# A change to a kernel

A Trainium2 kernel in raw Bass. Each change is traced through the code before it is run; then its result is given, and at the end why.

## The inputs

From the reference program:

~~~python
kernel_name = 'mk_macaron_d1_jaxref_r8_966a44'
_drawn_inputs = setup_inputs
def setup_inputs(seed: int=0):
    np.random.seed(seed)
    _w = jnp.asarray
    def _L0_attn_setup():
        import jax, jax.numpy as jnp
        import numpy as np
        HIDDEN = 256
        KEY_DIM = 256
        NUM_HEADS = 16
        EPS = 1e-05
        def rms_norm(x, w, eps=EPS):
            ms = jnp.mean(x * x, axis=-1, keepdims=True)
            return x * jax.lax.rsqrt(ms + eps) * w
        key = jax.random.key(seed)
        ks = jax.random.split(key, 6)
        bound = 1.0 / np.sqrt(HIDDEN)
        x = jax.random.normal(ks[0], (2, 256, HIDDEN), dtype=jnp.float32)
        rms_w = jnp.ones((HIDDEN,), dtype=jnp.float32)
        Wq = jax.random.uniform(ks[1], (HIDDEN, KEY_DIM), jnp.float32, -bound, bound)
        Wk = jax.random.uniform(ks[2], (HIDDEN, KEY_DIM), jnp.float32, -bound, bound)
        Wv = jax.random.uniform(ks[3], (HIDDEN, KEY_DIM), jnp.float32, -bound, bound)
        Wo = jax.random.uniform(ks[4], (KEY_DIM, HIDDEN), jnp.float32, -bound, bound)
        return {'x': x, 'rms_w': rms_w, 'Wq': Wq, 'Wk': Wk, 'Wv': Wv, 'Wo': Wo}
    _L0_attn_in = _L0_attn_setup()
    def _L0_ffn_setup():
        import jax, jax.numpy as jnp
        import numpy as np
        B, S, D, FF, E = (4, 256, 256, 1024, 2)
        key = jax.random.key(seed)
        k0, k1, k2, k3, k4 = jax.random.split(key, 5)
        s = 0.02
        return {'hidden_states': jax.random.normal(k0, (B, S, D), jnp.float32), 'gate_w': jax.random.normal(k1, (E, D), jnp.float32) * s, 'w_gate': jax.random.normal(k2, (E, FF, D), jnp.float32) * s, 'w_up': jax.random.normal(k3, (E, FF, D), jnp.float32) * s, 'w_down': jax.random.normal(k4, (E, D, FF), jnp.float32) * s}
    _L0_ffn_in = _L0_ffn_setup()
    _d = {'L0_attn_x': _L0_attn_in['x'], 'L0_attn_rms_w': _L0_attn_in['rms_w'], 'L0_attn_Wq': _L0_attn_in['Wq'], 'L0_attn_Wk': _L0_attn_in['Wk'], 'L0_attn_Wv': _L0_attn_in['Wv'], 'L0_attn_Wo': _L0_attn_in['Wo'], 'L0_ffn_gate_w': _L0_ffn_in['gate_w'], 'L0_ffn_w_gate': _L0_ffn_in['w_gate'], 'L0_ffn_w_up': _L0_ffn_in['w_up'], 'L0_ffn_w_down': _L0_ffn_in['w_down']}
    _x0 = _d['L0_attn_x']
    _d['L0_attn_x'] = jax.random.normal(jax.random.fold_in(jax.random.key(seed), 1), (8, 512, 256), dtype=_x0.dtype)
    del _x0
    return _d
def setup_inputs(seed=0):
    import zlib
    import numpy as np
    out = dict(_drawn_inputs(seed))
    spreads = {'L0_attn_rms_w': (1.0, 0.6)}
    factors = {'L0_attn_Wq': 8.0,
     'L0_attn_Wk': 8.0,
     'L0_attn_Wv': 2.836,
     'L0_attn_Wo': 2.777,
     'L0_ffn_gate_w': 5.196,
     'L0_ffn_w_gate': 3.817,
     'L0_ffn_w_up': 3.774,
     'L0_ffn_w_down': 3.773}
    for name, (base, spread) in spreads.items():
        noise = np.random.default_rng([zlib.crc32(name.encode()), seed]).standard_normal(out[name].shape)
        drawn = base * np.exp(spread * noise) if base else spread * noise
        out[name] = jnp.asarray(drawn.astype(out[name].dtype))
    for name, factor in factors.items():
        out[name] = (out[name] * factor).astype(out[name].dtype)
    return out
~~~

## The kernel

This version passes the check below. Parts that the changes do not touch are left out, as marked.

~~~python
from contextlib import ExitStack
import concourse.bass as bass
from concourse import mybir
F32 = mybir.dt.float32
F32R = mybir.dt.float32r
BF16 = mybir.dt.bfloat16
F16 = mybir.dt.float16
I32 = mybir.dt.int32
ALU = mybir.AluOpType
ACT = mybir.ActivationFunctionType
AX = mybir.AxisListType
P = 128
B, S, D = 8, 512, 256
E, FF = 2, 1024
H = 16
HD = D // H
T = S // P
# ... lines 18 to 35 stand in the diff
DE = 2 * FB * D
XSCALE = 2.0**11
H_SCALE = 2.0**-54
PASSES = [[("first", 0)], [("first", 1)], [("first", 2), ("first", 3)], [("first", 4), ("first", 5)], [("second", 0)],
# ... lines 40 to 45 left out
for batches, slots in zip(PASSES, SLOTS):
    ITEM_AT.append(ITEM_AT[-1] + len(batches))
    SLOT_AT.append(SLOT_AT[-1] + slots)
UNITS = [(n, s, q) for n, slots in enumerate(SLOTS) for s in range(slots) for q in range(2)]
# ... lines 50 to 58 stand in the diff
FIRST_LATE = min(u for u in SPARE if UNITS[u][0] >= 2)
S_FILLS = [[(0, 3, 0)], [(1, 3, 0)], [(0, 2, 0), (0, 0, 384)], [(1, 2, 0), (1, 0, 384)], [(0, 1, 0), (1, 1, 256)]]
ST_FILLS = [[(0, 0, 0)], [(1, 0, 0)], [(0, 1, 0), (0, 3, 384)], [(1, 1, 0), (1, 3, 384)], [(0, 2, 0), (1, 2, 256)]]
KINDS = len(S_FILLS)
FILLS = KINDS * PAIRS
PARTS = B * GROUPS
PROJ = [("q", 0), ("k", 0), ("v", 0), ("v", 1), ("q", 1), ("k", 1)]
NP = len(PROJ)
GU_PIECES, DOWN_PIECES = 8, 4
PIECES = GU_PIECES + DOWN_PIECES + KB
UNIT_POINTS = 6
SLOT_POINTS = 2 * UNIT_POINTS
PASS_AT = [SLOT_POINTS * at for at in SLOT_AT[:4]] + [336, 396, 462, 522, 630, 738, 798, 865]
PART_AT = 115
PART_POINTS = 21
FILL_POINTS = PART_POINTS / 10
LEAD = 33
PAIR_LAG = 9
# ... lines 77 to 83 stand in the diff
SOFTMAX_AT = 31
PV_LAG = 3
OUT_AT = [122, 123.5, 125.5, 127.5]
# ... lines 87 to 89 left out
START_AT = {("l_stats", 0): -60, ("l_stats", 1): -59.9, ("l_rstd", 0): -59.8, ("l_norm", 0): -59.7,
# ... lines 91 to 97 stand in the diff
def master():
    plan = []
    def put(at, *stage):
        plan.append((at, len(plan), stage))
# ... lines 102 to 105 left out
        for kb in range(KB):
# ... lines 107 to 113 left out
    for k, (n, i, what, b) in enumerate(ITEMS):
# ... lines 115 to 117 left out
        at = PASS_AT[n] - LEAD - PAIR_LAG * (len(PASSES[n]) - 1 - i)
# ... lines 119 to 122 left out
        for stage, part, off in ROUTE_STEPS:
# ... lines 124 to 128 left out
    for w, at in enumerate(MAX_AT):
        put(at, "w_max", w)
    for k, at in enumerate(SCALE_AT):
# ... lines 132 to 135 left out
    for b in range(B):
        first = GROUPS * b
        norm = [("stats", b, 0), ("stats", b, 1), ("rstd", b), ("norm", b), ("transpose", b, "attn", 0),
                ("transpose", b, "attn", 1)]
        for where, stage in zip(NORM_AT, norm):
            put(part_at(first, where), *stage)
# ... lines 142 to 148 stand in the diff
    for p in range(PARTS):
        put(part_at(p, QK_IN_AT[p % GROUPS]), "qk_in", p)
        for f in range(FILLS):
            put(part_at(p, f * FILL_POINTS), "scores", p, f)
            at = part_at(p, SOFTMAX_AT + (f + 0.5) * FILL_POINTS)
# ... lines 154 to 164 left out
        self.eng, self.sem, self.n = eng, sem, 0
# ... lines 166 to 169 left out
def macaron(nc, x, rms_w, gate_w, w_gate, w_up, w_down, w_attn, out):
    with ExitStack() as ctx:
        def sb(name, shape, dt):
            return ctx.enter_context(nc.sbuf_tensor(name, shape, dt))
        def bank(name):
            return ctx.enter_context(nc.psum_tensor(name, [P, S], F32))
        def sem(name):
            return ctx.enter_context(nc.semaphore(name))
# ... lines 178 to 183 left out
        x_buf = [sb(f"x_buf{n}", [P, T, D], F32) for n in range(XBUFS)]
        o_buf = sb("o_buf", [P, T, D], F32)
# ... lines 186 to 190 left out
        xt_hi = sb("xt_hi", [P, KB, S], F32R)
        xt_lo = sb("xt_lo", [P, KB, S], F32R)
# ... lines 193 to 207 stand in the diff
        ones = sb("ones", [P, P], BF16)
        ident16 = sb("ident16", [P, P], BF16)
# ... lines 210 to 212 left out
        rms_col = sb("rms_col", [P, KB], F32)
# ... lines 214 to 219 left out
        minus_mean = sb("minus_mean", [P, T], F32)
# ... lines 221 to 229 stand in the diff
        l_mean_var = sb("l_mean_var", [P, T, 2], F32)
# ... lines 231 to 242 left out
        place = [sb(f"place{n}", [P, T], I32) for n in range(ROUTES)]
# ... lines 244 to 263 stand in the diff
        small_in, x_in, x_out = sem("small_in"), sems("x_in", B), sems("x_out", B)
        max_saved, max_in = sem("max_saved"), sem("max_in")
        qk_saved, qk_loaded = sems("qk_saved", HALVES), sems("qk_loaded", GROUPS)
        zeroed, scattered, xt_loaded = sems("zeroed", 2), sem("scattered"), sem("xt_loaded")
        y_saved, gathered = sems("y_saved", 2), sem("gathered")
        const_ready, ones_ready, diff_ready = sem("const_ready"), sem("ones_ready"), sem("diff_ready")
        zero_ready, v_ones_ready = sem("zero_ready"), sem("v_ones_ready")
        w_sum_done, w_max_done, w_top_done, w_two_done, w_scale_done = (
            sem("w_sum_done"), sem("w_max_done"), sem("w_top_done"), sem("w_two_done"), sem("w_scale_done"))
        w_two_out = sem("w_two_out")
        w_hi_done, w_ready = sem("w_hi_done"), sem("w_ready")
        l_stats, l_rstd, l_xn, l_hi, l_lo = sem("l_stats"), sem("l_rstd"), sem("l_xn"), sem("l_hi"), sem("l_lo")
        l_dlogit, l_exp, l_prefix, l_pos = sem("l_dlogit"), sem("l_exp"), sem("l_prefix"), sem("l_pos")
        stats_done, rstd_done, res_scale_done = sem("stats_done"), sem("rstd_done"), sem("res_scale_done")
        xn_ready = sem("xn_ready")
        t_done, xt_hi_done, xt_lo_done = sem("t_done"), sem("xt_hi_done"), sem("xt_lo_done")
        g_done, u_done, tanh_done = sem("g_done"), sem("u_done"), sem("tanh_done")
# ... lines 281 to 291 stand in the diff
        def flat(ap):
            return ap.rearrange("p a b -> p (a b)")
# ... lines 294 to 297 left out
        raw, stage, split = [], [], []
        for e in range(E):
            for kind, w in ((0, w_gate), (1, w_up)):
# ... lines 301 to 307 stand in the diff
            for q in range(2):
# ... lines 309 to 313 left out
        for kb in range(KB):
# ... lines 315 to 321 left out
        sets = {st[1:3]: n for n, st in enumerate([st for st in order if st[0] == "transpose" and st[3] == 0])}
        free, last = {}, None
        for st in order:
# ... lines 325 to 331 stand in the diff
                        "w_scale": lambda k: (w_scale_done, k + 1)}[st[0]](*st[1:])
# ... lines 333 to 340 left out
        def up_bank(u):
            return ps_st if u in SPARE else ps_u
# ... lines 343 to 348 stand in the diff
        @block.sync
        def _(sp):
            def batch_view(ap, b):
                return ap[b].rearrange("(i p) d -> p i d", p=P)
            sp.dma_start(x_of(0)[:], batch_view(x, 0)).then_inc(x_in[0], 16)
# ... lines 354 to 358 left out
            for w in range(PIECES):
                sp.dma_start(stage[w], raw[w]).then_inc(w_in[w], 16)
                if w == GU_PIECES // 2 - 1:
                    sp.wait_ge(zero_ready, 1)
                    zero(0, range(SLOTS[0]))
                elif w == GU_PIECES + DOWN_PIECES - 1:
                    sp.dma_start(x_of(1)[:], batch_view(x, 1)).then_inc(x_in[1], 16)
            for st in order:
# ... lines 367 to 376 stand in the diff
                    sp.wait_ge(scattered, 64 * ITEM_AT[n + 1])
                    if n >= 2:
                        sp.wait_ge(u_done, 2 * SLOT_AT[n - 1])
                    sp.dma_start_transpose(x_t_of(n), x_sorted[n % 2][0:P * SLOTS[n], :]).then_inc(xt_loaded, 16)
# ... lines 381 to 383 left out
                elif what == "x_update" and ITEMS[st[1]][2] == "second":
                    k = st[1]
# ... lines 386 to 396 stand in the diff
                    p = st[1]
                    b, r = p // GROUPS, p % GROUPS
# ... lines 399 to 424 stand in the diff
        def _(pool):
            link = Links(pool, pool_link)
# ... lines 427 to 440 left out
            link(pool.affine_select(out=mask_s[:], in_=mask_s[:], compare_op=ALU.is_ge,
# ... lines 442 to 448 stand in the diff
                what = st[0]
# ... lines 450 to 493 left out
                elif what == "rstd":
# ... lines 495 to 501 left out
                    pool.tensor_tensor(shifts[:, 1], scales[:, 1], minus_mean[:], ALU.mult).then_inc(rstd_done, 1)
                    link(pool.tensor_tensor(scales[:, 0], tmp_pool[:, 0], minus_half[:], ALU.pow))
                    pool.tensor_tensor(shifts[:, 0], scales[:, 0], minus_mean[:], ALU.mult)
                    pool.tensor_scalar(res_scale[:], scales[:, 0], 1.0, None,
# ... lines 506 to 514 stand in the diff
                    for c in (slice(0, S // 2), slice(S // 2, S)):
                        pool.tensor_tensor(h_lo[:, u % 2, c], hid[:, u % 2, c], h_hi[:, u % 2, c],
                                           ALU.subtract).then_inc(h_lo_done, 1)
# ... lines 518 to 523 left out
        def _(act):
            for st in order:
                what = st[0]
                if what == "w_max" and st[1] >= GU_PIECES:
                    w = st[1]
                    act.wait_ge(w_in[w], 16)
                    if w > GU_PIECES:
                        act.wait_ge(w_sum_done, w - GU_PIECES)
                    act.activation(flat(hid[:]), stage[w], ACT.Abs,
                                   accum_out=w_max[:, w:w + 1]).then_inc(w_sum_done, 1)
# ... lines 534 to 545 stand in the diff
                    if n:
# ... lines 547 to 591 left out
                elif what == "norm":
# ... lines 593 to 599 stand in the diff
                        ins = act.activation(xn[:, i, :], x_of(b)[:, i, :], ACT.Identity,
                                             bias=shifts[:, 1, i:i + 1], scale=scales[:, 1, i:i + 1])
                    ins.then_inc(xn_ready, 1)
                elif what == "transpose":
# ... lines 604 to 608 left out
                    scale = rms_col[:, kb:kb + 1] if kind == "attn" else 1.0
                    act.activation(xt_hi[:, kb, :], ps_m[:], ACT.Copy, scale=scale).then_inc(xt_hi_done, 1)
                elif what == "proj":
# ... lines 612 to 614 left out
                    if kind == "v":
# ... lines 616 to 619 left out
                        act.activation(v_parts[b % 2][:, 2 * g:2 * g + 2, :, 0:HD],
                                       ps_m[:].rearrange("p (i h d) -> p i h d", i=2, h=H),
                                       ACT.Copy).then_inc(part1_done, 1)
                    else:
                        if g:
                            act.wait_ge(qk_saved[0], 32 * (b + 1))
# ... lines 626 to 658 stand in the diff
            dve.wait_ge(small_in, 32)
            dve.tensor_tensor(w_diff[:], o_buf[:, 0, :], o_buf[:, 1, :], ALU.subtract).then_inc(diff_ready, 1)
            dve.wait_ge(diff_ready, 1)
            for st in order:
                what = st[0]
                if what == "w_max" and st[1] < GU_PIECES:
                    w = st[1]
                    dve.wait_ge(w_in[w], 16)
                    ins = dve.tensor_reduce(w_max[:, w:w + 1], stage[w], AX.X, ALU.max, apply_absolute_value=True)
                    if w == GU_PIECES - 1:
                        link(ins)
# ... lines 670 to 682 stand in the diff
                    dve.tensor_copy(w_two16[:], w_two[:].bitcast(F32)).then_inc(w_two_done, 1)
                    dve.wait_ge(w_two_out, k + 1)
                    ins = dve.tensor_copy(w_scale[:, k], ps_m[:, 0:2])
                    if k == 0:
                        link(ins)
                        dve.tensor_scalar(y_scale[:], w_scale[:, 0, 0:1], w_scale[:, 0, 0:1], H_SCALE * 2.0**24,
                                          ALU.mult, ALU.mult)
                        ins = dve.tensor_scalar(g_scale[:], w_scale[:, 0, 1:2], 0.5 / XSCALE, None, ALU.mult)
# ... lines 691 to 698 stand in the diff
                    dve.wait_ge(w_hi_done, w + 1)
                    if w < GU_PIECES + DOWN_PIECES:
                        ins = dve.scalar_tensor_tensor(out=split[w][1], in0=stage[w],
# ... lines 702 to 708 stand in the diff
                    kind, b = ITEMS[n][2:]
# ... lines 710 to 806 left out
                elif what == "proj":
                    b, m = st[1:]
# ... lines 809 to 838 stand in the diff
                    h = 2 * (f // KINDS)
                    if f % KINDS == KINDS - 1:
                        ins = dve.tensor_reduce(row_min[:, p % 2, h:h + 2, 1], ps_s[:].rearrange("p (h n) -> p h n", h=2),
                                                AX.X, ALU.min)
                    else:
                        for hh, i, at in S_FILLS[f % KINDS]:
                            ins = dve.tensor_reduce(row_min[:, p % 2, h + hh, i:i + 1], ps_s[:, at:at + P * (i + 1)],
                                                    AX.X, ALU.min)
                    ins.then_inc(max_done, 1)
                elif what == "max_parts":
                    p = st[1]
                    dve.wait_ge(max_done, FILLS * (p + 1))
# ... lines 851 to 858 stand in the diff
                                      ALU.subtract).then_inc(max_parts_done, 1)
                elif what == "p_lo" and st[2] % KINDS < KINDS - 1:
                    f = FILLS * st[1] + st[2]
                    dve.wait_ge(exp_done, f + 1)
                    dve.tensor_tensor(p_lo[:, f % 4], p_f32[:, f % 3], p_hi[:, f % 4],
                                      ALU.subtract).then_inc(lo_done, 1)
                elif what == "o_norm":
                    p, r = st[1:]
                    b = p // GROUPS
                    pair = PAIRS * p + r
# ... lines 869 to 877 stand in the diff
                    dve.tensor_tensor(o_buf[:, :, at:at + 2 * HD].rearrange("p i (h d) -> p h i d", h=2), o_sum[:],
                                      recip[:].unsqueeze(3).to_broadcast([P, 2, T, HD]),
                                      ALU.mult).then_inc(o_normed, 1)
                elif what == "out_proj":
                    b, g = st[1:]
                    dve.wait_ge(wo_done, 2 * b + g + 1)
                    dve.tensor_tensor(flat(x_of(b)[:, 2 * g:2 * g + 2, :]), ps_m[:],
                                      flat(x_of(b)[:, 2 * g:2 * g + 2, :]), ALU.add).then_inc(x_c_ready, 1)
        @block.tensor
        def _(pe):
# ... lines 888 to 910 left out
            for st in order:
# ... lines 912 to 997 left out
                elif what == "proj":
# ... lines 999 to 1004 left out
                    if kind == "v":
                        for t in range(2):
                            cols = slice((2 * g + t) * P, (2 * g + t + 1) * P)
# ... lines 1008 to 1011 left out
                    else:
                        at = (WQ if kind == "q" else WK) + g * P
# ... lines 1014 to 1016 left out
                elif what == "scores":
                    p, f = st[1:]
                    if f == 0:
                        pe.wait_ge(qk_loaded[p % GROUPS], 192 * (p // GROUPS + 1))
                    if FILLS * p + f:
                        pe.wait_ge(max_done, FILLS * p + f)
                    else:
                        pe.wait_ge(gated, LAST_EARLY + 1)
# ... lines 1025 to 1031 stand in the diff
                    ins.then_inc(s_done, 1)
# ... lines 1033 to 1053 stand in the diff
                elif what == "pv":
                    p, f = st[1:]
                    b, n = p // GROUPS, FILLS * p + f
                    pe.wait_ge(*lo_of(n))
# ... lines 1058 to 1064 stand in the diff
                            for part in (p_hi, p_lo):
                                ins = pe.matmul(ps_o[n // KINDS % 2][:, hh, i, :],
                                                part[:, n % 4, at + (i - j) * P:at + (i - j + 1) * P],
                                                v_parts[b % 2][:, j, h, :],
# ... lines 1069 to 1071 left out
                elif what == "out_proj":
# ... lines 1073 to 1075 left out
                    for t in range(2):
                        i = 2 * g + t
                        cols = slice(i * P, (i + 1) * P)
# ... lines 1079 to 1083 left out
def kernel(L0_attn_x, L0_attn_rms_w, L0_attn_Wq, L0_attn_Wk, L0_attn_Wv, L0_attn_Wo, L0_ffn_gate_w,
# ... lines 1085 to 1092 left out
    attn = np.concatenate([np.asarray(w) for w in (L0_attn_Wq, L0_attn_Wk, L0_attn_Wv, L0_attn_Wo)], axis=1)
# ... lines 1094 to 1103 left out
    args = [nc.dram_tensor(n, a.shape, mybir.dt.from_np(a.dtype), kind="ExternalInput").ap()
            for n, a in arrays.items()]
    args.append(nc.dram_tensor("out", (B, S, D), F32, kind="ExternalOutput").ap())
# ... lines 1107 to 1109 left out
~~~

## The check

Each version is built for the chip and then run in the instruction-level simulator with its race detector on. The run must end, and the outputs must be finite and agree with the reference within bounds. A version can fail by a data race, a semaphore race, a deadlock, NaN or inf, wrong values, a read of memory that it has not written, or a refusal by the build. The simulator fills memory that was never written with NaN and refuses most reads of bytes that still belong to an earlier tile. The race detector takes semaphore waits and drains, with what follows from them, as order. Queue order serves between TensorE's matmuls and transposes, except in the row-tile case below; on another engine it does not order a compute instruction's write after an earlier compute instruction's read, whatever the distance. It also counts as data races, when nothing orders them, two engines on one PSUM bank and 32-partition quadrant, reads included; two matmuls from different row tiles of one tiling mode into one bank and quadrant; and two Pool instructions in which different Q7 cores both read or both write the same 16 partitions, the cores being counted from each operand's start partition. A wait on an engine's compute instruction covers its earlier compute instructions. Most reads of SBUF or PSUM bytes last written under another tensor's name are refused, padding included.

## Change 1, to the kernel above

~~~diff
--- before.py
+++ after.py
@@ -18,18 +18,20 @@
 KB = D // P
 FB = FF // P
 EPS = 1e-5
-QSCALE = -1.0 / 16.0
 HUGE = 3e38
-TWO_ONES = 1.0 + 0x3F80 / 2**23
-QPART = [0, 1, 2, 0, 1, 0]
-KPART = [0, 0, 0, 1, 1, 2]
+QPART = [0, 1, 0]
+KPART = [0, 0, 1]
 ROWS = HD * len(QPART)
-VW = 3 * HD + 1
+MAX_ROWS = 3
+HEAD_AT = P // 2
+VW = 2 * HD + 1
 HALVES = 2
 HH = H // HALVES
 GROUPS = 4
 HG = H // GROUPS
 PAIRS = HG // 2
+ATTN_EXP = 5
+MAX_SCALE = 2.0**15
 WQ, WK, WV, WO = 0, D, 2 * D, 3 * D
 QF = FB // 2
 WE = 2 * 2 * KB * FF
@@ -50,9 +52,9 @@
 MAX_SLOTS = max(SLOTS)
 PLACES = MAX_SLOTS * P
 MAX_COUNT = 2**10
-XBUFS = 6
+XBUFS = B
 ROUTES = 4
-ONES_UNIT = 19
+ONES_UNIT = 8
 SPARE = [u for u, (n, s, q) in enumerate(UNITS)
          if q == 1 and n in (0, 1, len(PASSES) - 1) and (n, s) != (1, SLOTS[1] - 1)]
 LAST_EARLY = max(u for u in SPARE if UNITS[u][0] < 2)
@@ -77,7 +79,7 @@
 NORM_AT = [-40, -39.5, -38.5, -36, -34, -32.4]
 RESIDUAL_AT = -33
 PROJ_AT = [-30.7, -28.2, -25.7, -23.2, -20.7, -18.2]
-REST_LAG = 1.7
+STORE_LAG = 1.0
 QK_IN_AT = [-22, -16, -14, -14]
 MAX_PARTS_AT = 21.5
 ROW_MAX_AT = 24
@@ -91,7 +93,7 @@
             ("l_split", 0): -59.6, ("l_dlogit", 0): -56.5, ("l_exp", 0): -56.4, ("l_prefix", 0): -55.9,
             ("l_pos", 0): -55.8, ("l_coef", 0): 20, ("l_scatter", 0): -55, ("l_load", 0): -54}
 MAX_AT = [-59, -58, -57, -56, -55, -54, -53, -52, -51.2, -51, -46.8, -46.6]
-SCALE_AT = [-50.5, 3.9]
+SCALE_AT = [-50.5, 3.9, 23]
 SPLIT_AT = [-50, -49, -48, -47, -46, 1.2, 2.2, 4, 5, 7, 13, 15, 26, 28]
 def part_at(p, point):
     return PART_AT + PART_POINTS * p + point
@@ -142,7 +144,7 @@
         put(part_at(first, RESIDUAL_AT), "residual", b)
         for m in range(NP):
             put(part_at(first, PROJ_AT[m]), "proj", b, m)
-            put(part_at(first, PROJ_AT[m] + REST_LAG), "proj_rest", b, m)
+            put(part_at(first, PROJ_AT[m] + STORE_LAG), "qk_store", b, m)
         out = [("transpose", b, "o", 0), ("transpose", b, "o", 1), ("out_proj", b, 0), ("out_proj", b, 1)]
         for where, stage in zip(OUT_AT, out):
             put(part_at(first, where), *stage)
@@ -193,15 +195,14 @@
         hid = sb("hid", [P, 2, S], F32)
         h_hi = sb("h_hi", [P, 2, S], F16)
         h_lo = sb("h_lo", [P, 2, S], BF16)
-        qt = sb("qt", [P, H, S], BF16)
-        kt = sb("kt", [P, H, S], BF16)
-        v_parts = [sb(f"v_parts{n}", [P, T, H, VW], BF16) for n in range(2)]
-        area = sb("area", [P, 12 * S], F32)
+        qt = sb("qt", [P, H // 2, S], F16)
+        kt = sb("kt", [P, H // 2, S], F16)
+        v_parts = [sb(f"v_parts{n}", [P, T, H, VW], F16) for n in range(2)]
+        area = sb("area", [P, 11 * S], F32)
         xn = area[:, 0:T * D].rearrange("p (i d) -> p i d", i=T)
-        rest = area[:, 0:2 * S].rearrange("p (r n) -> p r n", r=2)
-        qk_parts = area[:, 2 * S:5 * S].bitcast(BF16).rearrange("p (c r n) -> p c r n", c=2, r=3)
-        p_f32 = area[:, 5 * S:8 * S].rearrange("p (r n) -> p r n", r=3)
-        p_f16 = area[:, 8 * S:12 * S].bitcast(F16).rearrange("p (k r n) -> p k r n", k=2, r=4)
+        qk_parts = area[:, 2 * S:4 * S].bitcast(F16).rearrange("p (c r n) -> p c r n", c=2, r=2)
+        p_f32 = area[:, 4 * S:7 * S].rearrange("p (r n) -> p r n", r=3)
+        p_f16 = area[:, 7 * S:11 * S].bitcast(F16).rearrange("p (k r n) -> p k r n", k=2, r=4)
         p_hi, p_lo = p_f16[:, 0], p_f16[:, 1]
         ident = sb("ident", [P, P], F32)
         upper = sb("upper", [P, P], BF16)
@@ -221,9 +222,9 @@
         res_scale = sb("res_scale", [P, T], F32)
         tmp_pool = sb("tmp_pool", [P, 2, T], F32)
         row_min = sb("row_min", [P, 2, HG, T], F32)
-        max_parts = sb("max_parts", [P, 3, HG * T], BF16)
+        max_parts = sb("max_parts", [P, MAX_ROWS, HG * T], F16)
         max_rest = sb("max_rest", [P, HG * T], F32)
-        max_rows = sb("max_rows", [3 * HG * T, P], BF16)
+        max_rows = sb("max_rows", [MAX_ROWS * HG * T, P], F16)
         o_sum = sb("o_sum", [P, 2, T, HD], F32)
         recip = sb("recip", [P, 2, T], F32)
         l_bn6 = sb("l_bn6", [P, T, 6], F32)
@@ -244,20 +245,23 @@
         coef = [sb(f"coef{n}", [P, T], F32) for n in range(ROUTES)]
         low_count = [sb(f"low_count{n}", [1, 1], I32) for n in range(3)]
         w_max = sb("w_max", [P, GU_PIECES + DOWN_PIECES], F32)
-        w_max1 = sb("w_max1", [P, 2], F32)
+        w_max1 = sb("w_max1", [P, 3], F32)
+        wa_max = sb("wa_max", [P, KB], F32)
+        rms_abs = sb("rms_abs", [P, KB], F32)
         w_top = sb("w_top", [1, 1], F32)
         w_exp = sb("w_exp", [1, 2], I32)
         w_two = sb("w_two", [1, 2], I32)
         w_two16 = sb("w_two16", [1, 2], BF16)
-        w_scale = sb("w_scale", [P, 2, 2], F32)
+        w_scale = sb("w_scale", [P, 3, 2], F32)
         g_scale = sb("g_scale", [P, 1], F32)
         y_scale = sb("y_scale", [P, 1], F32)
+        s_scale = sb("s_scale", [P, 1], F32)
         ps_g, ps_u, ps_y = bank("ps_g"), bank("ps_u"), bank("ps_y")
         ps_s, ps_st, ps_m = bank("ps_s"), bank("ps_st"), bank("ps_m")
         ps_v = [bank(f"ps_v{n}") for n in range(2)]
         ps_o = [v[:, 0:2 * T * VW].rearrange("p (h i c) -> p h i c", h=2, i=T) for v in ps_v]
-        qk_scratch = nc.dram_tensor("qk_scratch", [2 * HALVES, 3, HH, HD, S], BF16, kind="Internal").ap()
-        max_scratch = nc.dram_tensor("max_scratch", [GROUPS, 3 * HG * T, P], BF16, kind="Internal").ap()
+        qk_scratch = nc.dram_tensor("qk_scratch", [2 * HALVES, 2, HH, HD, S], F16, kind="Internal").ap()
+        max_scratch = nc.dram_tensor("max_scratch", [GROUPS, MAX_ROWS * HG * T, P], F16, kind="Internal").ap()
         x_sorted = [nc.dram_tensor(f"x_sorted{n}", [PLACES, 2 * D], F16, kind="Internal").ap() for n in range(2)]
         y_sorted = [nc.dram_tensor(f"y_sorted{n}", [PLACES, D], F32, kind="Internal").ap() for n in range(2)]
         w_in = sems("w_in", PIECES)
@@ -281,11 +285,11 @@
         gated, h_done = sem("gated"), sem("h_done")
         h_hi_done, h_lo_done = sem("h_hi_done"), sem("h_lo_done")
         down_done, y_copied, x_updated = sem("down_done"), sem("y_copied"), sem("x_updated")
-        proj_done, part1_done, rest_done, part2_done, part3_done = (
-            sem("proj_done"), sem("part1_done"), sem("rest_done"), sem("part2_done"), sem("part3_done"))
+        proj_done, part1_done, part2_done = sem("proj_done"), sem("part1_done"), sem("part2_done")
         s_done, max_done, max_parts_done, mt_done, max_rows_done = (
             sem("s_done"), sem("max_done"), sem("max_parts_done"), sem("mt_done"), sem("max_rows_done"))
         st_done, exp_done, pv_done = sem("st_done"), sem("exp_done"), sem("pv_done")
+        s_scale_done = sem("s_scale_done")
         lo_done, lo_pool_done = sem("lo_done"), sem("lo_pool_done")
         o_summed, o_normed, wo_done, x_c_ready = sem("o_summed"), sem("o_normed"), sem("wo_done"), sem("x_c_ready")
         dve_link, pool_link = sem("dve_link"), sem("pool_link")
@@ -301,7 +305,10 @@
                 for kb in range(KB):
                     n = 2 * kind + kb
                     raw.append(w[:, e, kb, :])
-                    stage.append(flat((qt, kt)[e][:, 4 * n:4 * n + 4, :].bitcast(F32)))
+                    if e == 0:
+                        stage.append(flat((qt, kt)[kind][:, 4 * kb:4 * kb + 4, :].bitcast(F32)))
+                    else:
+                        stage.append(flat(x_buf[(2, 5, 6, 7)[n]][:]))
                     split.append([w16[:, e * WE + w_at(kind, part, kb, 0):e * WE + w_at(kind, part, kb, FF)]
                                   for part in range(2)])
         for e in range(E):
@@ -325,7 +332,7 @@
             if st[0] in ("transpose", "proj", "out_proj", "row_max", "l_prefix", "w_scale"):
                 free[st] = last
                 last = {"transpose": lambda b, kind, kb: (xt_lo_done, 2 * sets[b, kind] + kb + 1),
-                        "proj": lambda b, m: (rest_done, NP * b + m + 1),
+                        "proj": lambda b, m: (part2_done, NP * b + m + 1),
                         "out_proj": lambda b, g: (x_c_ready, 2 * b + g + 1),
                         "row_max": lambda p: (max_rows_done, p + 1),
                         "l_prefix": lambda k, part: (l_pos, k + 1),
@@ -343,6 +350,9 @@
         def bank_user(u):
             same = [v for v in range(max(u - 2, 0), u) if (v in SPARE) == (u in SPARE)]
             return same[-1] if same else None
+        def head(h, rows):
+            at = HEAD_AT * (h % 2)
+            return slice(at, at + rows), h // 2
         def x_t_of(n):
             return x_t[n % 2][:, 0:2 * KB * P * SLOTS[n]].rearrange("p (c t) -> p c t", c=2 * KB)
         block = ctx.enter_context(nc.Block())
@@ -367,10 +377,7 @@
                 what = st[0]
                 if what == "x_load":
                     b = st[1]
-                    if b >= XBUFS:
-                        sp.wait_ge(x_out[b - XBUFS], 16)
-                    elif b >= 3:
-                        sp.wait_ge(w_ready, PIECES)
+                    sp.wait_ge(w_ready, PIECES)
                     sp.dma_start(x_of(b)[:], batch_view(x, b)).then_inc(x_in[b], 16)
                 elif what == "l_load":
                     n = st[1]
@@ -386,11 +393,11 @@
                     b = ITEMS[k][3]
                     sp.wait_ge(x_updated, k + 1)
                     sp.dma_start(batch_view(out, b), x_of(b)[:]).then_inc(x_out[b], 16)
-                elif what == "proj_rest" and PROJ[st[2]][0] != "v":
+                elif what == "qk_store" and PROJ[st[2]][0] != "v":
                     b, m = st[1:]
                     kind, g = PROJ[m]
                     c = "qk".index(kind)
-                    sp.wait_ge(part3_done, NP * b + m + 1)
+                    sp.wait_ge(part2_done, NP * b + m + 1)
                     sp.dma_start(qk_scratch[2 * g + c].rearrange("r h d t -> (h d) r t"),
                                  qk_parts[:, c]).then_inc(qk_saved[g], 16)
                 elif what == "qk_in":
@@ -399,26 +406,29 @@
                     g = r * HALVES // GROUPS
                     sp.wait_ge(qk_saved[g], 32 * (b + 1))
                     if b == 0:
-                        sp.wait_ge(w_ready, PIECES)
+                        sp.wait_ge(ones_ready, 2)
                     else:
                         sp.wait_ge(st_done, FILLS * (p - GROUPS + 1))
-                    to = slice(HG * r, HG * r + HG)
+                    to = slice(PAIRS * r, PAIRS * r + PAIRS)
                     of = slice(HG * r - HH * g, HG * r - HH * g + HG)
-                    for n in range(len(QPART)):
-                        rows = slice(HD * n, HD * n + HD)
-                        sp.dma_start(qt[rows, to, :], qk_scratch[2 * g, QPART[n], of].rearrange(
-                            "h d t -> d h t")).then_inc(qk_loaded[r], 16)
-                        sp.dma_start(kt[rows, to, :], qk_scratch[2 * g + 1, KPART[n], of].rearrange(
-                            "h d t -> d h t")).then_inc(qk_loaded[r], 16)
+                    for hh in range(2):
+                        for n in range(len(QPART)):
+                            rows = slice(HEAD_AT * hh + HD * n, HEAD_AT * hh + HD * n + HD)
+                            sp.dma_start(qt[rows, to, :], qk_scratch[2 * g, QPART[n], of].rearrange(
+                                "(h two) d t -> two d h t", two=2)[hh]).then_inc(qk_loaded[r], 16)
+                            sp.dma_start(kt[rows, to, :], qk_scratch[2 * g + 1, KPART[n], of].rearrange(
+                                "(h two) d t -> two d h t", two=2)[hh]).then_inc(qk_loaded[r], 16)
                 elif what == "row_max":
                     p = st[1]
                     g = p % GROUPS
-                    heads = slice(HG * g, HG * g + HG)
+                    to = slice(PAIRS * g, PAIRS * g + PAIRS)
                     sp.wait_ge(max_rows_done, p + 1)
                     sp.dma_start(max_scratch[g], max_rows[:]).then_inc(max_saved, 16)
                     sp.wait_ge(max_saved, 16 * (p + 1))
-                    sp.dma_start(qt[ROWS:ROWS + 3, heads].rearrange("r h t -> r (h t)"),
-                                 max_scratch[g].rearrange("(r n) s -> r (n s)", r=3)).then_inc(max_in, 16)
+                    for hh in range(2):
+                        at = HEAD_AT * hh + ROWS
+                        sp.dma_start(qt[at:at + MAX_ROWS, to, :], max_scratch[g].rearrange(
+                            "(r h two i) s -> two r h (i s)", r=MAX_ROWS, two=2, i=T)[hh]).then_inc(max_in, 16)
             for b in range(B):
                 sp.wait_ge(x_out[b], 16)
         @block.gpsimd
@@ -442,7 +452,7 @@
                                     fill=HUGE, base=0, pattern=[[-1, P]], channel_multiplier=1))
             for n in range(2):
                 pool.memset(sel0[n][:], 0.0)
-                pool.memset(v_parts[n][:, :, :, 3 * HD:], 1.0).then_inc(v_ones_ready, 1)
+                pool.memset(v_parts[n][:, :, :, 2 * HD:], 1.0).then_inc(v_ones_ready, 1)
             pool.memset(minus_half[:], -0.5).then_inc(const_ready, 1)
             pool.wait_ge(const_ready, 1)
             for st in order:
@@ -506,9 +516,8 @@
                                        ALU.add).then_inc(res_scale_done, 1)
                 elif what == "ones":
                     pool.wait_ge(w_ready, GU_PIECES)
-                    pool.wait_ge(h_lo_done, 2 * ONES_UNIT + 2)
-                    pool.memset(kt[ROWS:ROWS + 3].bitcast(F32), TWO_ONES).then_inc(ones_ready, 1)
-                    pool.wait_ge(ones_ready, 1)
+                    for at in (HEAD_AT // 2, HEAD_AT + HEAD_AT // 2):
+                        pool.memset(kt[at:at + HEAD_AT // 2], MAX_SCALE).then_inc(ones_ready, 1)
                 elif what == "h_split":
                     u = st[1]
                     pool.wait_ge(h_hi_done, u + 1)
@@ -534,12 +543,15 @@
                 elif what == "w_split":
                     w = st[1]
                     act.wait_ge(w_in[w], 16)
-                    scale = 1.0
-                    if w < GU_PIECES + DOWN_PIECES:
-                        of = w // GU_PIECES
-                        act.wait_ge(w_scale_done, of + 1)
-                        scale = w_scale[:, of, 0:1]
-                    act.activation(split[w][0], stage[w], ACT.Copy, scale=scale).then_inc(w_hi_done, 1)
+                    of = 2 if w >= GU_PIECES + DOWN_PIECES else w // GU_PIECES
+                    act.wait_ge(w_scale_done, of + 1)
+                    if of < 2:
+                        ins = act.activation(split[w][0], stage[w], ACT.Copy, scale=w_scale[:, of, 0:1])
+                    else:
+                        for inv, cols in enumerate((slice(0, WO), slice(WO, WO + D))):
+                            ins = act.activation(split[w][0][:, cols], stage[w][:, cols], ACT.Copy,
+                                                 scale=w_scale[:, of, inv:inv + 1])
+                    ins.then_inc(w_hi_done, 1)
                 elif what == "l_norm":
                     n = st[1]
                     act.wait_ge(l_rstd, n + 1)
@@ -593,7 +605,7 @@
                     b = st[1]
                     act.wait_ge(rstd_done, b + 1)
                     if b:
-                        act.wait_ge(part3_done, NP * b)
+                        act.wait_ge(t_done, 2 * sets[b - 1, "attn"] + 2)
                     else:
                         act.wait_ge(w_ready, GU_PIECES + DOWN_PIECES)
                     for i in range(T):
@@ -626,33 +638,24 @@
                         elif b:
                             act.wait_ge(qk_saved[1], 32 * b)
                         act.activation(qk_parts[:, "qk".index(kind), 0, :], ps_m[:], ACT.Copy,
-                                       scale=QSCALE if kind == "q" else 1.0).then_inc(part1_done, 1)
-                elif what == "proj_rest":
-                    b, m = st[1:]
-                    kind, g = PROJ[m]
-                    act.wait_ge(rest_done, NP * b + m + 1)
-                    if kind == "v":
-                        act.activation(v_parts[b % 2][:, 2 * g:2 * g + 2, :, HD:2 * HD],
-                                       rest[:, m % 2, :].rearrange("p (i h d) -> p i h d", i=2, h=H),
-                                       ACT.Copy).then_inc(part2_done, 1)
-                    else:
-                        act.activation(qk_parts[:, "qk".index(kind), 1, :], rest[:, m % 2, :],
-                                       ACT.Copy).then_inc(part2_done, 1)
+                                       scale=-1.0 if kind == "q" else 1.0).then_inc(part1_done, 1)
                 elif what == "row_max":
                     p = st[1]
                     act.wait_ge(mt_done, p + 1)
                     if p:
                         act.wait_ge(max_saved, 16 * p)
-                    act.activation(max_rows[:], ps_m[0:3 * HG * T, 0:P], ACT.Copy).then_inc(max_rows_done, 1)
+                    act.activation(max_rows[:], ps_m[0:MAX_ROWS * HG * T, 0:P], ACT.Copy).then_inc(max_rows_done, 1)
                 elif what == "exp":
                     f = FILLS * st[1] + st[2]
                     act.wait_ge(st_done, f + 1)
+                    if f == 0:
+                        act.wait_ge(s_scale_done, 1)
                     if f >= 3:
                         act.wait_ge(*lo_of(f - 3))
                     if f >= 4:
                         act.wait_ge(pv_done, f - 3)
-                    act.activation(p_f32[:, f % 3], ps_st[:], ACT.Exp, scale=-1.0)
-                    act.activation(p_hi[:, f % 4], ps_st[:], ACT.Exp, scale=-1.0).then_inc(exp_done, 1)
+                    act.activation(p_f32[:, f % 3], ps_st[:], ACT.Exp, scale=s_scale[:])
+                    act.activation(p_hi[:, f % 4], ps_st[:], ACT.Exp, scale=s_scale[:]).then_inc(exp_done, 1)
         @block.vector
         def _(dve):
             link = Links(dve, dve_link)
@@ -670,13 +673,25 @@
                         dve.tensor_reduce(w_max1[:, 0:1], w_max[:, 0:GU_PIECES], AX.X, ALU.max).then_inc(w_max_done, 1)
                 elif what == "w_scale":
                     k = st[1]
-                    if k:
+                    if k == 1:
                         dve.wait_ge(w_sum_done, DOWN_PIECES)
                         dve.tensor_reduce(w_max1[:, 1:2], w_max[:, GU_PIECES:], AX.X, ALU.max).then_inc(w_max_done, 1)
+                    elif k == 2:
+                        dve.scalar_tensor_tensor(out=rms_abs[:], in0=rms_col[:], scalar=-1.0, in1=rms_col[:],
+                                                 op0=ALU.mult, op1=ALU.max)
+                        for kb in range(KB):
+                            w = GU_PIECES + DOWN_PIECES + kb
+                            dve.wait_ge(w_in[w], 16)
+                            ins = dve.tensor_reduce(wa_max[:, kb:kb + 1], stage[w][:, 0:WO], AX.X, ALU.max,
+                                                    apply_absolute_value=True)
+                        link(ins)
+                        link(dve.tensor_tensor(wa_max[:], wa_max[:], rms_abs[:], ALU.mult))
+                        dve.tensor_reduce(w_max1[:, 2:3], wa_max[:], AX.X, ALU.max).then_inc(w_max_done, 1)
                     dve.wait_ge(w_top_done, k + 1)
                     link(dve.tensor_reduce(w_top[:], ps_m[0:1, 0:P], AX.X, ALU.max))
                     link(dve.tensor_scalar(w_exp[:, 0:1], w_top[:].bitcast(I32), 23, None, ALU.logical_shift_right))
-                    link(dve.tensor_scalar(w_exp[:, 0:1], w_exp[:, 0:1], -1, 268, ALU.mult, ALU.add))
+                    link(dve.tensor_scalar(w_exp[:, 0:1], w_exp[:, 0:1], -1, 253 + (ATTN_EXP if k == 2 else 15),
+                                           ALU.mult, ALU.add))
                     link(dve.tensor_scalar(w_exp[:, 0:1], w_exp[:, 0:1], 240, None, ALU.min))
                     link(dve.tensor_scalar(w_exp[:, 1:2], w_exp[:, 0:1], -1, 254, ALU.mult, ALU.add))
                     link(dve.tensor_scalar(w_two[:], w_exp[:], 23, None, ALU.logical_shift_left))
@@ -691,8 +706,12 @@
                         ins.then_inc(w_scale_done, 1)
                     else:
                         ins.then_inc(w_scale_done, 1)
-                        dve.wait_ge(w_scale_done, 2)
-                        link(dve.tensor_scalar(y_scale[:], y_scale[:], w_scale[:, 1, 0:1], None, ALU.mult))
+                        dve.wait_ge(w_scale_done, k + 1)
+                        if k == 1:
+                            link(dve.tensor_scalar(y_scale[:], y_scale[:], w_scale[:, 1, 0:1], None, ALU.mult))
+                        else:
+                            dve.tensor_scalar(s_scale[:], w_scale[:, 2, 1:2], w_scale[:, 2, 1:2], -1.0 / 16.0,
+                                              ALU.mult, ALU.mult).then_inc(s_scale_done, 1)
                     dve.wait_ge(w_scale_done, k + 1)
                 elif what == "w_split":
                     w = st[1]
@@ -702,7 +721,11 @@
                                                        scalar=w_scale[:, w // GU_PIECES, 0:1],
                                                        in1=split[w][0], op0=ALU.mult, op1=ALU.subtract)
                     else:
-                        ins = dve.tensor_tensor(split[w][1], stage[w], split[w][0].bitcast(F32), ALU.subtract)
+                        for inv, cols in enumerate((slice(0, WO), slice(WO, WO + D))):
+                            ins = dve.scalar_tensor_tensor(out=split[w][1][:, cols], in0=stage[w][:, cols],
+                                                           scalar=w_scale[:, 2, inv:inv + 1],
+                                                           in1=split[w][0][:, cols].bitcast(F32), op0=ALU.mult,
+                                                           op1=ALU.subtract)
                     ins.then_inc(w_ready, 1)
                 elif what == "l_stats":
                     n, part = st[1:]
@@ -809,30 +832,15 @@
                     kind, g = PROJ[m]
                     dve.wait_ge(part1_done, NP * b + m + 1)
                     if kind == "v":
-                        ins = dve.tensor_tensor(
-                            rest[:, m % 2, :].rearrange("p (i h d) -> p i h d", i=2, h=H),
-                            ps_m[:].rearrange("p (i h d) -> p i h d", i=2, h=H),
-                            v_parts[b % 2][:, 2 * g:2 * g + 2, :, 0:HD], ALU.subtract)
-                    else:
-                        ins = dve.scalar_tensor_tensor(out=rest[:, m % 2, :], in0=ps_m[:],
-                                                       scalar=QSCALE if kind == "q" else 1.0,
-                                                       in1=qk_parts[:, "qk".index(kind), 0, :], op0=ALU.mult,
-                                                       op1=ALU.subtract)
-                    ins.then_inc(rest_done, 1)
-                elif what == "proj_rest":
-                    b, m = st[1:]
-                    kind, g = PROJ[m]
-                    dve.wait_ge(part2_done, NP * b + m + 1)
-                    if kind == "v":
-                        ins = dve.tensor_tensor(
-                            v_parts[b % 2][:, 2 * g:2 * g + 2, :, 2 * HD:3 * HD],
-                            rest[:, m % 2, :].rearrange("p (i h d) -> p i h d", i=2, h=H),
-                            v_parts[b % 2][:, 2 * g:2 * g + 2, :, HD:2 * HD], ALU.subtract)
+                        ins = dve.tensor_tensor(v_parts[b % 2][:, 2 * g:2 * g + 2, :, HD:2 * HD],
+                                                ps_m[:].rearrange("p (i h d) -> p i h d", i=2, h=H),
+                                                v_parts[b % 2][:, 2 * g:2 * g + 2, :, 0:HD], ALU.subtract)
                     else:
                         c = "qk".index(kind)
-                        ins = dve.tensor_tensor(qk_parts[:, c, 2, :], rest[:, m % 2, :],
-                                                qk_parts[:, c, 1, :], ALU.subtract)
-                    ins.then_inc(part3_done, 1)
+                        ins = dve.scalar_tensor_tensor(out=qk_parts[:, c, 1, :], in0=ps_m[:],
+                                                       scalar=-1.0 if kind == "q" else 1.0, in1=qk_parts[:, c, 0, :],
+                                                       op0=ALU.mult, op1=ALU.subtract)
+                    ins.then_inc(part2_done, 1)
                 elif what == "scores":
                     p, f = st[1:]
                     dve.wait_ge(s_done, FILLS * p + f + 1)
@@ -851,8 +859,8 @@
                     if p:
                         dve.wait_ge(mt_done, p)
                     minima = row_min[:, p % 2].rearrange("p h i -> p (h i)")
-                    link(dve.tensor_scalar(max_parts[:, 0, :], minima, -1.0, None, ALU.mult))
-                    link(dve.scalar_tensor_tensor(out=max_rest[:], in0=minima, scalar=-1.0, in1=max_parts[:, 0, :],
+                    link(dve.tensor_scalar(max_parts[:, 0, :], minima, -1.0 / MAX_SCALE, None, ALU.mult))
+                    link(dve.scalar_tensor_tensor(out=max_rest[:], in0=minima, scalar=-1.0 / MAX_SCALE, in1=max_parts[:, 0, :],
                                                   op0=ALU.mult, op1=ALU.subtract))
                     link(dve.tensor_copy(max_parts[:, 1, :], max_rest[:]))
                     dve.tensor_tensor(max_parts[:, 2, :], max_rest[:], max_parts[:, 1, :],
@@ -869,9 +877,9 @@
                     dve.wait_ge(pv_done, KINDS * (pair + 1))
                     if p % GROUPS == 0 and r == 0 and b:
                         dve.wait_ge(t_done, 2 * sets[b - 1, "o"] + 2)
-                    dve.tensor_reduce(o_sum[:], ps_o[pair % 2][:, :, :, 0:3 * HD].rearrange("p h i (r d) -> p h i d r", r=3),
+                    dve.tensor_reduce(o_sum[:], ps_o[pair % 2][:, :, :, 0:2 * HD].rearrange("p h i (r d) -> p h i d r", r=2),
                                       AX.X, ALU.add)
-                    ins = dve.reciprocal(recip[:], ps_o[pair % 2][:, :, :, 3 * HD])
+                    ins = dve.reciprocal(recip[:], ps_o[pair % 2][:, :, :, 2 * HD])
                     ins.then_inc(o_summed, 1)
                     dve.wait_ge(o_summed, pair + 1)
                     at = HD * (HG * (p % GROUPS) + 2 * r)
@@ -1025,7 +1033,8 @@
                     for n, (hh, i, at) in enumerate(S_FILLS[f % KINDS]):
                         h = HG * (p % GROUPS) + 2 * (f // KINDS) + hh
                         keys = P * (i + 1)
-                        pe.matmul(ps_s[:, at:at + keys], qt[0:ROWS, h, i * P:keys], kt[0:ROWS, h, 0:keys],
+                        rows, pair = head(h, ROWS)
+                        pe.matmul(ps_s[:, at:at + keys], qt[rows, pair, i * P:keys], kt[rows, pair, 0:keys],
                                   start=n == 0, stop=False, skip_group_check=True)
                         ins = pe.matmul(ps_s[:, at + i * P:at + keys], ident16[:], mask_s[:], start=False, stop=True,
                                         skip_group_check=True)
@@ -1033,21 +1042,21 @@
                 elif what == "row_max":
                     p = st[1]
                     pe.wait_ge(max_parts_done, p + 1)
-                    pe.matmul(ps_m[0:3 * HG * T, 0:P], max_parts[:].rearrange("p r n -> p (r n)"), ident16[:],
+                    pe.matmul(ps_m[0:MAX_ROWS * HG * T, 0:P], max_parts[:].rearrange("p r n -> p (r n)"), ident16[:],
                               start=True, stop=True).then_inc(mt_done, 1)
                 elif what == "scores_t":
                     p, f = st[1:]
                     if f == 0:
-                        pe.wait_ge(max_in, 16 * (p + 1))
+                        pe.wait_ge(max_in, 32 * (p + 1))
                         if p == 0:
-                            pe.wait_ge(ones_ready, 1)
                             pe.wait_ge(h_done, LAST_EARLY + 1)
                     if FILLS * p + f:
                         pe.wait_ge(exp_done, FILLS * p + f)
                     for n, (hh, j, at) in enumerate(ST_FILLS[f % KINDS]):
                         h = HG * (p % GROUPS) + 2 * (f // KINDS) + hh
-                        pe.matmul(ps_st[:, at:at + S - P * j], kt[0:ROWS + 3, h, j * P:(j + 1) * P],
-                                  qt[0:ROWS + 3, h, j * P:S], start=n == 0, stop=False, skip_group_check=True)
+                        rows, pair = head(h, ROWS + MAX_ROWS)
+                        pe.matmul(ps_st[:, at:at + S - P * j], kt[rows, pair, j * P:(j + 1) * P],
+                                  qt[rows, pair, j * P:S], start=n == 0, stop=False, skip_group_check=True)
                         ins = pe.matmul(ps_st[:, at:at + P], ident16[:], mask_t[:], start=False, stop=True,
                                         skip_group_check=True)
                     ins.then_inc(st_done, 1)
@@ -1058,7 +1067,7 @@
                     if f % KINDS == 0 and n >= 2 * KINDS:
                         pe.wait_ge(o_summed, n // KINDS - 1)
                     if f == 0 and p % GROUPS == 0:
-                        pe.wait_ge(part3_done, NP * b + 4)
+                        pe.wait_ge(part2_done, NP * b + 4)
                     for hh, j, at in ST_FILLS[f % KINDS]:
                         h = HG * (p % GROUPS) + 2 * (f // KINDS) + hh
                         for i in range(j, T):
~~~

### Trace

1. Hunks in order.
- Constants: QPART/KPART have 3 entries, ROWS = 48, MAX_ROWS = 3, HEAD_AT = 64, VW = 33, MAX_SCALE = 2^15.
- XBUFS = 8, ONES_UNIT = 8; STORE_LAG; third SCALE_AT entry; stage "qk_store" replaces "proj_rest".
- qt, kt become [128, 8, 512] F16; v_parts F16; area 11·S, `rest` removed; max_parts, max_rows F16; new wa_max, rms_abs, s_scale; DRAM scratch in F16.
- Semaphores rest_done, part3_done removed; s_scale_done added.
- Staging: e = 0 in qt/kt, e = 1 in x_buf 2, 5, 6, 7. `free` for proj is part2_done. `head()` places odd heads at partition 64.
- SP: x_load waits w_ready; qk_store; qk_in and row_max loads per hh.
- Pool: ones column at 2·HD; "ones" memsets kt[32:64], kt[96:128], drops the h_lo_done wait and its own ones_ready wait.
- ACT: scaled attention w_split; norm waits t_done; proj scale −1/1; Exp scale s_scale.
- DVE: w_scale k = 2; attention w_split; proj writes part 1 directly; max_parts scaled; o_norm over 2 parts.
- PE: score matmuls on `rows, pair`; max_in 32·(p+1); ones_ready wait dropped; pv waits part2_done.

2. Semaphore counts. qk_in issues 2·3·2 = 12 DMAs, 192 per group, matching `192 * (p // GROUPS + 1)`. max_in gains 32 per part; PE waits 32 at p = 0, 1024 at p = 31. Can part p+1's increments fill p's count? SP for p+1 waits max_rows_done ≥ p+2, which follows PE's row_max(p+1). ROW_MAX_AT puts that at 21 + 24 = 45, after scores_t(p, 0) near SOFTMAX_AT 31 on the same PE stream. Closed by that wait chain.

3. Row tiles in scores. head(h, 48) gives rows 0:48 for even h and 64:112 for odd h. In "scores" these slices are both stationary and moving operands. The Trainium skill, TensorE: Matmul & The Clock Gate, states that the row tile follows from the operands' start partition. So even heads run in the row tile at 0 and odd heads in the row tile at 64. Before the change every score matmul started at partition 0. All of them write ps_s, one bank, 128 output partitions (qt columns i·P:keys, 128 wide), so all four quadrants.

4. Running the fills for p = 0, with h = 2·(f // 5) + hh.
- f = 0: (0,3,0), h = 0, rows 0:48, ps_s[:, 0:512], then the mask matmul on 384:512.
- f = 1: h = 1, rows 64:112. It waits `max_done` ≥ 1, which follows DVE's wait on s_done ≥ 1, an increment on the last matmul of f = 0. Ordered across fills.
- f = 2: both entries hh = 0; f = 3: both hh = 1. One tile each, queue order serves.
- f = 4: `[(0, 1, 0), (1, 1, 256)]`. First h = 0, rows 0:48 into ps_s[:, 0:256]; mask into 128:256; then h = 1, rows 64:112 into ps_s[:, 256:512]; mask into 384:512.
Does anything but queue order separate the two tiled matmuls of f = 4? The loop holds no wait; `ins.then_inc(s_done, 1)` comes after it. The full-array ident16 matmul between them carries no semaphore or drain, and the check excludes queue order across row tiles. The Trainium skill, PSUM — Partial Sum Buffer, states that different row tiles may not access one bank at once and that software must synchronise them; disjoint columns in the bank do not help. Both matmuls have 48 operand rows and 128 output partitions, so the tiling mode is the same. This is an unordered pair in one bank and quadrant, on every schedule, first at p = 0, f = 4, again at f = 9 (h = 2, 3) and in each part up to p = 31.

5. scores_t has the same shape: ST_FILLS[4] = `[(0, 2, 0), (1, 2, 256)]`, rows 0:51 then 64:115 into ps_st[:, 0:256] and [:, 256:512], no wait between. It is met later than step 4.

6. kt memsets. The last staging readers of qt/kt are pieces 0..3. `pool.wait_ge(w_ready, GU_PIECES)` covers DVE's split, and that followed `w_hi_done`, covering ACT. Pieces of 4·512 F16 are 1024 F32 words = FF. The memsets cover partitions 32..63 and 96..127; qk_in for b = 0 overwrites 32..47 and 96..111 after `sp.wait_ge(ones_ready, 2)`, leaving 2^15 in rows 48..50 and 112..114. PE reaches those rows through qk_loaded, which follows that wait. Do the two memsets conflict under the check's Pool rule? With cores counted from each start partition, the two write disjoint 16-partition groups. The other Pool writers of those partitions act on other tensors. sel0 memsets and the place of "ones" in `order` are left out.

7. Does b ≥ 1 qk_in disturb the constant rows? It writes only 0..47 and 64..111, after st_done for the group's earlier use. row_max writes qt rows 48..50 and 112..114, pairs `to`; its earlier reader scores_t(p−4) precedes PE's row_max(p), linked by mt_done and max_rows_done. Layouts agree: pair index 2r + (h−4r)//2 = h // 2, and `(r h two i)` matches max_parts' (r, head, i) order.

8. xn. With `rest` gone, norm(b) for b ≥ 1 waits t_done for batch b−1's attention transposes, the readers of xn. Part 1 of qk_parts is written by DVE after part1_done, which ACT raised after its qk_saved waits. The store waits part2_done = 6b+m+1, covering both parts. Ordered.

9. x_buf staging. x_load waits w_ready ≥ 14, after the last split; x_buf 0 and 1 are not used for e = 1. The down and attention staging buffers and the x_load positions are left out, so a clash or cycle there cannot be judged.

10. w_scale k = 2. rms_abs is written before the linked reduce, and a wait on that instruction covers earlier ones. w_in[12], w_in[13] precede the reads. SCALE_AT 23 precedes SPLIT_AT 26 and 28. rms_col's load and PE's handling of k = 2 are left out. s_scale is waited at f = 0.

11. Values. The scale 2^(5−1−e) brings max|W|·|rms| below 32; q = Σ over 256 terms stays at a few hundred, inside F16. Scores near 10^5..10^6 divided by 2^15 fit F16, and 32768 is below 65504. s_scale = −inv²/16 undoes both factors; Wo takes inv. Two F16 parts keep about 22 bits. The row_max matmul now pairs F16 max_parts with BF16 ident16; the Trainium skill does not say whether mixed 16-bit operands are refused. If mask_t holds HUGE, as mask_s's fill does, times a negative scale it gives exp → 0; its setup is left out.

12. Space. x_buf grows 2·4 KiB; qt and kt shrink 16 KiB, area 2 KiB, v_parts from 2·6272 to 2·4224 bytes. Net smaller. ps_o needs 264 columns of 512.

13. Weighing. The printed lines show no build refusal, with the mixed-dtype matmul an open possibility. Counts and hand-offs close. The row-tile pair in fill 4 of "scores" is certain on every schedule and is met at p = 0, before any output; the ps_st pair follows. The forecast is a data race on PSUM bank ps_s.

Verdict before the run: it fails with a data race (chance of passing: 14 in 100).

### Result

The version failed with a data race.

~~~text
RaceCondition: Serialization hazard (Pool instruction with Q7 core 2 writing SBUF partitions 32-47 then Pool instruction with Q7 core 0 writing SBUF partitions 32-47): the earlier instruction is Pool instruction #59 and engine Pool is only synchronized with Pool instructions through #57 when the current instruction issues; two Q7 cores both reading, or both writing, the same 16 SBUF partitions at the same time can corrupt data and hang the Pool engine (seen on trn2 hardware). Make the Pool engine wait for the earlier instruction's completion before it issues the current one.
Earlier instruction:
I-945 :  PL TensorTensor out=[dt.bfloat16@h_lo_set+256:[[1024, 128], [1, 256]]] in=[dt.float32@hid_set+256:[[1024, 128], [1, 256]], dt.float16@h_hi_set+256:[[1024, 128], [1, 256]]] op=AluOpType.subtract  update:S[h_lo_done]++1
Current instruction:
I-947 :  PL Memset wait:S[w_ready]>=8 out=[dt.float16@kt_set+131072:[[4096, 32], [1, 4096]]] mode=Const constant=30720  update:S[ones_ready]++1
~~~

## Trying a fix

The message names two Pool writers of partitions 32-47. I-945, Pool #59, is `h_split`'s second-half subtraction into `h_lo`, offset 256, hence an even unit; it starts at partition 0, so core 2 writes 32-47. I-947 is `pool.memset(kt[at:at + HEAD_AT // 2], MAX_SCALE)` at 32, where core 0 writes them. Pool is synchronised only through #57. Different tensors do not excuse this, as step 6 assumed. The change dropped `pool.wait_ge(h_lo_done, 2 * ONES_UNIT + 2)`; `w_ready` covers no recent Pool work. The dropped `pool.wait_ge(ones_ready, 1)` leaves the same slip behind the memsets, before the next full-partition Pool write. A repair must order Pool on both sides: 18 counts through unit 8, then both `ones_ready` counts. The memsets themselves are disjoint. "ones" likely follows unit 8; its placement is left out.

~~~diff
--- before.py
+++ after.py
@@ -517,6 +517,8 @@
                 elif what == "ones":
                     pool.wait_ge(w_ready, GU_PIECES)
+                    pool.wait_ge(h_lo_done, 2 * ONES_UNIT + 2)
                     for at in (HEAD_AT // 2, HEAD_AT + HEAD_AT // 2):
                         pool.memset(kt[at:at + HEAD_AT // 2], MAX_SCALE).then_inc(ones_ready, 1)
+                    pool.wait_ge(ones_ready, 2)
                 elif what == "h_split":
                     u = st[1]
~~~

Units 0 to 8 raise `h_lo_done` to 18, so the first wait covers #59 and every earlier Pool compute instruction. The two memsets raise `ones_ready` to 2, so later Pool work follows them. If "ones" stood before unit 8 the first wait would deadlock, but the even unit in the message speaks against it. The larger risk is fill 4 of `scores`: two row tiles write `ps_s`, separated only by a full-array matmul, which may or may not serve as order. Chance of passing: 66 in 100.

The patched version failed with a data race.

~~~text
PsumBankConflict: PSUM bank conflict (core 0): PE WRITE(ps_s) and the earlier PE WRITE(ps_s) both use PSUM bank 3, partitions 0-31, and nothing orders them: the earlier instruction is PE instruction #1335 and engine PE is only synchronized with PE instructions through #1310. PSUM collision: two Tensor Engine matmuls from different row tiles (stationary operands at SBUF partitions 0 and 64, tiling mode 64x128) write the same PSUM bank quadrant (partitions 0-127 and 0-127) without ordering. The PE array runs different row tiles of one tiling mode concurrently; on trn2 this is NRT error 1004 (PSUM_COLLISION) at 4 or more fp32 columns per matmul and silently wrong sums at 1-2 columns. Order the two with a semaphore wait, or put them on different banks. (neuron-cc's scheduler fences such pairs, in a pass concourse does not run; Tile serializes the accesses to each PSUM bank.)
[cut]
~~~

### A second try, on top of the first

The Pool fault is gone; another that it hid now shows, the one step 4 named. The printed message, cut at its end, names two PE writes to `ps_s`, bank 3, from row tiles 0 and 64 in mode 64x128; PE is synchronised only through #1310, the earlier write being #1335. Only fill kind 4 mixes tiles: `(0, 1, 0), (1, 1, 256)` has `head` give rows 0:48, then 64:112, because the change set `HEAD_AT = P // 2`. The check does not take the mask matmul between them as order. `max_done` orders successive fills. `ST_FILLS[4]` repeats the slip in `ps_st` with rows 0:51 and 64:115. PE must wait for the first head's completion before the second. Linking its mask matmul in both loops does this and keeps the packed heads and fills.

~~~diff
--- before.py
+++ after.py
@@ -293,5 +293,5 @@
         lo_done, lo_pool_done = sem("lo_done"), sem("lo_pool_done")
         o_summed, o_normed, wo_done, x_c_ready = sem("o_summed"), sem("o_normed"), sem("wo_done"), sem("x_c_ready")
-        dve_link, pool_link = sem("dve_link"), sem("pool_link")
+        dve_link, pool_link, pe_link = sem("dve_link"), sem("pool_link"), sem("pe_link")
         def flat(ap):
             return ap.rearrange("p a b -> p (a b)")
@@ -896,4 +896,5 @@
         @block.tensor
         def _(pe):
+            tile_link = Links(pe, pe_link)
             def three(out_ap, a, b, first, last, check=True):
                 n = len(a)
@@ -1041,4 +1042,6 @@
                         ins = pe.matmul(ps_s[:, at + i * P:at + keys], ident16[:], mask_s[:], start=False, stop=True,
                                         skip_group_check=True)
+                        if f % KINDS == KINDS - 1 and n == 0:
+                            tile_link(ins)
                     ins.then_inc(s_done, 1)
                 elif what == "row_max":
@@ -1062,4 +1065,6 @@
                         ins = pe.matmul(ps_st[:, at:at + P], ident16[:], mask_t[:], start=False, stop=True,
                                         skip_group_check=True)
+                        if f % KINDS == KINDS - 1 and n == 0:
+                            tile_link(ins)
                     ins.then_inc(st_done, 1)
                 elif what == "pv":
~~~

The linked mask matmul follows the first head's matmul, so the wait covers both before the other row tile starts. `Links` keeps its own count across both loops: 4 links a part, 128 in all. The final matmul still raises `s_done` or `st_done` once. The helper's body is left out and is likely engine-neutral; one semaphore is added after two were removed. The remaining risks are a later hand-off in unprinted lines and the F16 accuracy. Chance of passing: 77 in 100.

The patched version passed the check.

The run confirms that both faults are gone under the check; the patched version was not run on a chip. The patch cures them by adding the missing waits. No run tested alone the `ones_ready` wait or the `ps_st` link. Unit 8's place and the body of `Links` were guesses at left-out lines.

## Why change 1 failed

Pool: two different Q7 cores may not write the same 16 partitions unordered, whichever tensors they write, and each operand's cores count from its own start partition. The rule comes from the check and the message, which reports such harm on trn2. Before the change, `pool.wait_ge(h_lo_done, 2 * ONES_UNIT + 2)` before the memset and `pool.wait_ge(ones_ready, 1)` after it protected these lines.

TensorE: the check, like the Trainium skill's page on PSUM, lets no two matmuls from different row tiles of one tiling mode write one bank and quadrant unordered. The second message shows that the check does not take a full-array matmul between them as order. Before the change, operands such as `qt[0:ROWS, h, i * P:keys]` all started at partition 0, so queue order served.

The trace in hindsight. The verdict was right, but the first fault reported was not the forecast one. Steps 3 and 4 found a real second fault, which the run after the Pool repair confirmed in ps_s. Step 5's ps_st pair was not reported by any run.

Step 6 dismissed the Pool race with "act on other tensors", although the rule goes by partitions and cores. It also called the sel0 memsets left out, though the diff prints `pool.memset(sel0[n][:], 0.0)`. Step 1 listed both dropped waits, and no step traced them. Step 13's "Counts and hand-offs close" is false, and "ones" precedes "scores" through `sp.wait_ge(ones_ready, 2)`.

Step 2's position for scores_t rested on left-out lines; steps 9 and 10 flagged theirs. The build accepted the F16 by BF16 matmul doubted in step 11.

To carry over. When a change removes waits around a Pool instruction, or moves the start partition of its operand, compare its cores, counted from each operand's start, with those of the Pool instructions before and after it, whatever tensors they touch. If different cores both write, or both read, the same 16 partitions, the check requires a completion wait or a drain between them. When a change moves matmul operands to another start partition, look also for two row tiles of one tiling mode that write one PSUM bank and quadrant with nothing but queue order between them.
